# A change to a kernel

A Trainium2 kernel in raw Bass. Each change is traced through the code before it is run; then its result is given, and at the end why.

## The inputs

From the reference program:

~~~python
kernel_name = 'mk_conv_seq_d2_conv_nhwc256_r4_d6868b'
~~~

The reference program's inputs, by name, type and shape:

~~~text
x: float32 [1, 64, 64, 64]
L0_conv_sin_i: float32 [1, 64, 16]
L0_conv_cos_i: float32 [1, 64, 16]
L0_conv_sin_j: float32 [1, 64, 16]
L0_conv_cos_j: float32 [1, 64, 16]
L0_conv_gia: float32 [64]
L0_conv_bia: float32 [64]
L0_conv_gib: float32 [64]
L0_conv_bib: float32 [64]
L0_conv_Wq_i: float32 [64, 64]
L0_conv_Wkv_i: float32 [64, 128]
L0_conv_Wo_i: float32 [64, 64]
L0_conv_bo_i: float32 [64]
L0_conv_gja: float32 [64]
L0_conv_bja: float32 [64]
L0_conv_gjb: float32 [64]
L0_conv_bjb: float32 [64]
L0_conv_Wq_j: float32 [64, 64]
L0_conv_Wkv_j: float32 [64, 128]
L0_conv_Wo_j: float32 [64, 64]
L0_conv_bo_j: float32 [64]
L1_conv_ln1_w: float32 [64]
L1_conv_ln1_b: float32 [64]
L1_conv_in_proj_w: float32 [328, 64]
L1_conv_conv_w: float32 [192, 4]
L1_conv_conv_b: float32 [192]
L1_conv_dt_bias: float32 [8]
L1_conv_A_log: float32 [8]
L1_conv_D_param: float32 [8]
L1_conv_ssm_norm_w: float32 [128]
L1_conv_out_proj_w: float32 [64, 128]
L1_conv_ff_g: float32 [64]
L1_conv_ff_v: float32 [64, 64]
L1_conv_ff_b: float32 [64]
L1_conv_ln2_w: float32 [64]
L1_conv_ln2_b: float32 [64]
L1_conv_fc1_g: float32 [64]
L1_conv_fc1_v: float32 [64, 64]
L1_conv_fc1_b: float32 [64]
L1_conv_fc2_g: float32 [64]
L1_conv_fc2_v: float32 [64, 64]
L1_conv_fc2_b: float32 [64]
~~~

## The kernel

This version passes the check below. Parts that the changes do not touch are left out, as marked.

~~~python
from contextlib import ExitStack
import numpy as np
import concourse.bass as bass
from concourse import mybir
F32 = mybir.dt.float32
ALU = mybir.AluOpType
ACT = mybir.ActivationFunctionType
AX = mybir.AxisListType.X
P = 128
GRID = 64
DIM = 64
HEADS, HD = 4, 16
SSM_H, SSM_P, STATE = 8, 16, 32
INNER = SSM_H * SSM_P
LN_EPS = 1e-5
TILES = GRID // 2
CT = 8
CHUNKS = TILES // CT
# ... lines 19 to 25 stand in the diff
              cos_i=CW, sin_i=CW, w_xbc=INNER + 2 * STATE, tap_a=INNER + 2 * STATE, tap_b=INNER + 2 * STATE,
              w_dt=SSM_H, w_z=2 * P, w_out=2 * P, norm_w=2 * P, ff_vt=DIM, fc1_vt=P, fc2_vt=P,
              ff_v=DIM, fc1_v=DIM, fc2_v=DIM, conv_bx=INNER, dt_bias=SSM_H, a_log=SSM_H, d_par=SSM_H)
COLS = dict(ga_j=1, ba_j=1, gb_j=1, bb_j=1, ga_i=1, ba_i=1, gb_i=1, bb_i=1, bo_j=1, bo_i=1, ln1_w=1,
            ln1_b=1, ln2_w=1, ln2_b=1, ff_g=1, ff_b=1, fc1_g=1, fc1_b=1, fc2_g=1, fc2_b=1, conv_bbc=1)
def offsets(widths):
    at, out = 0, {}
    for name, w in widths.items():
        out[name] = (at, at + w)
# ... lines 35 to 60 stand in the diff
PROJ_STEP = (22, 24, 29, 32, 34)
NORM_STEP = (25, 27, 32, 35, 37)
MLP_STEPS = ((28, 29, 30), (28, 30, 31), (36, 37, 38), (37, 38, 39), (38, 39, 40))
TAIL_STEP = 33
# ... lines 65 to 71 stand in the diff
    steps = {m: [] for m in range(SSM_STEPS)}
    for m in range(TILES // 2 - len(XP_STEP)):
        steps[m].append(("xp", len(XP_STEP) + m))
    for c in range(1, CHUNKS):
        steps[CT * (c - 1) + 2].append(("bc", c))
        steps[CT * (c - 1) + 4].append(("z0", c))
        steps[CT * (c - 1) + 5].append(("z1", c))
    for o in range(len(GROUPS)):
        steps[PROJ_STEP[o]] += [("ms", o), ("op", o)]
        steps[PROJ_STEP[o] + 1].append(("yo", o))
    for o in range(len(GROUPS)):
        for kind, at in zip(("f1", "f2", "fo"), MLP_STEPS[o]):
            steps[at].append((kind, o))
        steps[NORM_STEP[o]].append(("ht", o))
    return before, steps
def ring_plan(order, tail_at, scan_at):
    side, before, held, turn = [], [], [None, None, None], 0
    for r, use in enumerate(order[:tail_at + 2]):
        kind = use[0]
        if use == ("q", 0):
            banks = ()
        elif kind in ("k", "q", "v"):
            banks = (0, 1)
        elif kind in ("xr", "vt", "wo", "yt", "fold"):
            banks = (2,)
        else:
            banks = (turn % (3 if r < scan_at else 2),)
            turn = banks[0] + 1
        side.append(banks[0] if banks else 0)
        before.append([u for u in dict.fromkeys(held[b] for b in banks) if u])
        for b in banks:
            held[b] = use
    return side, before, held[2]
def build(nc, x, consts, params, cols, out):
# ... lines 106 to 112 stand in the diff
    ring_at = {use: r for r, use in enumerate(order)}
    tail_at = ring_at[next(u for m in range(TAIL_STEP, SSM_STEPS) for u in ssm_steps[m])]
    ring_side, ring_before, third_held = ring_plan(order, tail_at, ring_at[ssm_before[0]])
    x_v = x.rearrange("o (u t i) j c -> t i j (o u) c", t=2, i=2)
    x_rows = x.rearrange("o i (h j) c -> h (o i) (j c)", h=2)
    out_v = out.rearrange("o (u t i) j c -> t i j (o u) c", t=2, i=2)
    turned = nc.dram_tensor("attention_j_turned", (GRID, GRID, DIM), F32, kind="Internal").ap()
    turned_w = turned.rearrange("i (m g a k) c -> a m g i k c", m=2, g=CHUNKS, a=2)
    turned_r = turned.rearrange("(u t i) j c -> t i j u c", t=2, i=2)
    with ExitStack() as ctx:
        def sb(name, shape, where=ctx):
            return where.enter_context(nc.sbuf_tensor(name, shape, F32))
        def sem(name):
            return ctx.enter_context(nc.semaphore(name))
        ring = ctx.enter_context(nc.psum_tensor("ring", [P, 3 * CW], F32))
        score = ctx.enter_context(nc.psum_tensor("score", [P, 2 * CW], F32))
# ... lines 129 to 158 left out
        y_t = sb("y_t", [P, 2, CHUNKS, CW])
# ... lines 160 to 182 left out
        v_bd = sb("v_bd", [P, 2, CT * HEADS, 2 * HD], att)
        s_max = sb("s_max", [P, 2, 16], att)
        s_cen = sb("s_cen", [P, 2, 16, GRID], att)
# ... lines 186 to 190 left out
        wo_b = sb("wo_b", [P, CW], att)
        wo_e = sb("wo_e", [P, CW], att)
# ... lines 193 to 217 left out
        dt_tmp = y_t[:, 0, 0:3, :].rearrange("p a n -> p (a n)")[:, 0:5 * TILES * SSM_H].rearrange("p (k n) -> p k n", k=5)
        xth = [ap.rearrange("p (t n) -> p t n", t=4) for ap in (y_t[:, 1, 0, :], y_t[:, 0, 3, :])]
        y_sq = y_t[:, 0, 0:2, :]
        y_n, y_o = y_t[:, 0, 2, :], y_t[:, 0, 3, :]
        flat_back = [back[:, 4 * k:4 * k + 4, :].rearrange("p u n -> p (u n)") for k in range(4)]
        h_t, f_1 = flat_back[0:2], flat_back[2:4]
        rms_r, z_th, f_2, rms_l = y_t[:, 1, 0, :], y_t[:, 1, 1:3, :], y_t[:, 1, 1:3, :], y_t[:, 1, 3, :]
# ... lines 225 to 231 left out
        v_zeroed = sem("v_zeroed")
        sin_signed = sem("sin_signed")
        late_in = sem("late_in")
        mid_in = sem("mid_in")
# ... lines 236 to 271 left out
        s_maxed = sem("s_maxed")
        s_centred = sem("s_centred")
        exped = sem("exped")
# ... lines 275 to 280 left out
        wo_biased = sem("wo_biased")
        wo_exped = sem("wo_exped")
        y_ready = sem("y_ready")
# ... lines 284 to 335 left out
        def drained(eng, use):
            kind, g = use
            signal, count = {
                "xr": (xn_ready, g + 1), "v": (v_copied, g + 1), "k": (rotated, 4 * g + 2), "q": (rotated, 4 * g + 4),
                "vt": (v_ready, 2 * g + 2), "wo": (wo_biased, g + 1), "yt": (y_turned, g + 1),
                "xt": (x1_ready, g + 1), "ut": (u2_ready, g + 1), "bc": (bc_biased, g + 1),
                "z0": (z_ready, 2 * g + 1), "z1": (z_ready, 2 * g + 2), "xp": (dtv_ready, g + 1),
                "ms": (rms_logged, g + 1), "op": (y_normed, g + 1), "yo": (z1_ready, g + 1),
                "ht": (h_ready, g + 1), "f1": (f1_ready, g + 1), "f2": (f2_ready, g + 1),
                "fo": (o_added, g + 1), "fold": (w_out_ready, 1)}[kind]
# ... lines 346 to 387 left out
        def deep(ap, n):
            return ap.unsqueeze(2).broadcast_to([ap.shape[0], ap.shape[1], n])
# ... lines 390 to 398 left out
        def _(sp):
# ... lines 400 to 405 left out
            sp.dma_start(p_sb[:, first:late], params[:, first:late]).then_inc(mid_in, 16)
            sp.dma_start(p_sb[:, late:], params[:, late:]).then_inc(late_in, 16)
            def swap(g, slot):
                sp.wait_ge(rotated, 4 * g + 2 * slot + 2)
                if g >= 1:
                    sp.wait_ge((k_added, q_ready)[slot], g)
                for odd in range(2):
                    sp.dma_start(rot_swap[odd:P:2, slot, :], rot_sin[1 - odd:P:2, slot, :]).then_inc((k_swapped, q_swapped)[slot], 16)
# ... lines 414 to 447 left out
        def _(pe):
            def mm(dst, lhsT, rhs, start=True, stop=True):
                return pe.matmul(dst, lhsT, rhs, start=start, stop=stop, skip_group_check=True)
            def blank(n, cols):
                for _ in range(n):
                    mm(PT[0][:, 0:cols], y_t[:, 1, 3, 0:P], y_t[:, 1, 3, 0:cols])
# ... lines 454 to 458 left out
            blank(4, CW)
            pe.wait_ge(cols_in, 16)
            pe.wait_ge(params_in, 16)
            def biases(d):
                for k, which in enumerate(("ba", "bb", "bb")):
# ... lines 464 to 469 left out
            blank(2, CW)
            pe.wait_ge(ident_in, 16)
            def take(use):
# ... lines 473 to 476 left out
                elif r >= tail_at + 2:
# ... lines 478 to 482 left out
            def att_use(use):
                kind, g = use
                if kind in ("xt", "ut", "xp"):
                    ssm_use(use)
                    return
                dst = take(use)
                d, c = divmod(g, CHUNKS)
                if kind in ("q", "k", "v"):
                    at = DIM * ("q", "k", "v").index(kind)
                    pe.wait_ge(w_scaled, 2 * d + 2)
                    if d == 0:
                        pe.wait_ge(xn_ready, c + 1)
                    else:
                        pe.wait_ge(xi_ready, CHUNKS)
                    for r in range(2):
                        for a in range(2):
                            last = mm(half_of(use, r)[64 * a:64 * a + 64, :], w_att[d][64 * r:64 * r + 64, at:at + DIM],
                                      xn_cols(d, c, r, a))
                elif kind == "xr":
                    pe.wait_ge(ln_done, g + 1)
                    last = turn(dst, xhat[:, g % 2, :])
                elif kind == "vt":
                    pe.wait_ge(v_copied, g + 1)
                    last = turn(dst, v_sb[:, :])
                elif kind == "wo":
                    pe.wait_ge(o_ready, 2 * g + 2)
                    pe.wait_ge(mid_in, 16)
                    last = mm(dst[:, :], par("wo_j" if d == 0 else "wo_i"), o_t[:, g % 2, :])
                elif kind == "yt":
                    pe.wait_ge(y_ready, g + 1)
                    for u in range(2):
                        for k in range(2):
                            last = pe.transpose(dst[:, P * (2 * k + u):P * (2 * k + u) + P],
                                                y_t[:, 0, g, P * (2 * u + k):P * (2 * u + k) + P], cst("ident"))
                elif kind == "fold":
                    pe.wait_ge(out_scaled, 1)
                    for hh in range(2):
                        last = mm(dst[:, DIM * hh:DIM * hh + DIM], w_ops[:, P * hh:P * hh + P], par("ff_vt"))
                last.then_inc(ring_filled, 1)
            def ssm_use(use):
                kind, c = use
                dst = take(use)
                if kind == "xt":
                    pe.wait_ge(y_ready, CHUNKS + c + 1)
                    last = turn(dst, y_t[:, 1, c, :])
                elif kind == "ut":
                    pe.wait_ge(ln_done, CHUNKS + c + 1)
                    last = turn(dst, xhat[:, c % 2, :])
                elif kind == "bc":
                    pe.wait_ge(ut_in[c], 96)
                    pe.wait_ge(ut_here, 2 * c + 2)
                    for half, (w, u) in enumerate(((w_bca, ut_a), (w_bcb, ut_b))):
# ... lines 535 to 539 left out
                elif kind in ("z0", "z1"):
                    hh = int(kind[1])
                    last = mm(dst[:, :], par("w_z")[:, P * hh:P * hh + P], u2[:, c, :])
                elif kind == "xp":
# ... lines 544 to 552 left out
                elif kind == "ms":
# ... lines 554 to 561 left out
                elif kind == "op":
# ... lines 563 to 567 left out
                elif kind == "yo":
                    pe.wait_ge(yo_ready, c + 1)
                    last = turn(dst, y_o[:, in_chunk(c)], (GROUPS[c][1] - GROUPS[c][0]) // 2)
                elif kind == "ht":
                    pe.wait_ge(ln_done, 2 * CHUNKS + c + 1)
                    last = turn(dst, xhat[:, c % 2, :], (GROUPS[c][1] - GROUPS[c][0]) // 2)
                elif kind == "f1":
                    w = in_chunk(c)
                    pe.wait_ge(h_ready, c + 1)
                    last = mm(dst[:, 0:w.stop - w.start], par("fc1_vt"), h_t[side(c)][:, w])
                elif kind == "f2":
                    w = in_chunk(c)
                    pe.wait_ge(f1_ready, c + 1)
                    last = mm(dst[:, 0:w.stop - w.start], par("fc2_vt"), f_1[side(c)][:, w])
                elif kind == "fo":
                    pe.wait_ge(f2_ready, c + 1)
                    last = turn(dst, f_2[:, side(c), in_chunk(c)], (GROUPS[c][1] - GROUPS[c][0]) // 2)
                last.then_inc(ring_filled, 1)
            for use in att_steps[-1]:
                if use == ("k", 0):
                    blank(1, CW // 2)
                if use == ("xr", 1):
                    blank(2, CW // 2)
                att_use(use)
# ... lines 592 to 598 stand in the diff
                    g, u = divmod(n, 2)
                    if u == 0:
                        pe.wait_ge(q_ready, g + 1)
                        pe.wait_ge(k_ready, 2 * g + 2)
                    if n >= 1:
                        pe.wait_ge(s_centred, n)
                    for k in range(2):
                        for m in range(2):
                            at = CW // 2 * u + P * k + GRID * m
                            for a in range(2):
                                for hp in range(2):
                                    rows = slice(64 * a + 32 * hp, 64 * a + 32 * hp + 32)
                                    dst = SCORE[hp][64 * a:64 * a + 64, 256 * k:256 * k + 256]
# ... lines 612 to 617 stand in the diff
                    for hp in range(2):
# ... lines 619 to 625 stand in the diff
                    g, u = divmod(e, 2)
                    pe.wait_ge(p_copied, 2 * e + 2)
                    if u == 0:
                        pe.wait_ge(v_ready, 2 * g + 2)
                    if e >= 1:
                        pe.wait_ge(o_ready, e)
                    else:
                        pe.wait_ge(bias_here, 2)
                    pts = prob_t[:, e % 2, :, :].rearrange("p (hp k r) n -> p hp r k n", hp=2, k=2)
                    for k in range(2):
                        for a in range(2):
                            for h in range(HEADS):
                                mm(OUT[32 * h:32 * h + 32, P * k + GRID * a:P * k + GRID * a + GRID],
                                   v_bd[:, g % 2, 16 * u + 8 * k + 4 * a + h, :], pts[:, h // 2, h % 2, k, GRID * a:GRID * a + GRID])
# ... lines 640 to 646 stand in the diff
            for m in range(SSM_STEPS):
                if m < TILES:
                    pe.wait_ge(a_masked, m + 1)
                    if m >= LAPS:
                        pe.wait_ge(dec_exped, m - LAPS + 1)
                    mm(DEC[m % LAPS][:, :], cst("later"), a_msk[:, m % LAPS, :, :].rearrange("p h t -> p (h t)"))\
                        .then_inc(decayed, 1)
                e = m - 2
                if 0 <= e < TILES:
                    k = e // 4
                    pe.wait_ge(mixed, e + 1)
                    if e % 4 == 0:
                        pe.wait_ge(dtx_ready, 2 * k + 2)
                        pe.wait_ge(x_bd_ready, 2 * k + 2)
                        pe.wait_ge(d_ident_ready, 1)
                        if k >= 2:
                            pe.wait_ge(gated, k - 1)
                    for hh in range(2):
                        at = P * (e % 4) + GRID * hh
                        for term in range(2):
                            for h4 in range(4):
# ... lines 668 to 670 left out
                                last = mm(YT[k % 2][32 * h4:32 * h4 + 32, at:at + GRID], xs, rhs,
                                          start=term == 0, stop=term == 1)
                    last.then_inc(y_summed, 1)
                if m < TILES and m % 4 == 0:
# ... lines 675 to 682 left out
                    for t in range(4):
                        at = GRID * ((m + t) % CT)
                        for s in range(2):
                            rows = slice(STATE * s, STATE * s + STATE)
                            last = mm(GB[k % 2][64 * s:64 * s + 64, GRID * t:GRID * t + GRID],
                                      b_s[rows, c % 2, at:at + GRID], c_s[rows, c % 2, at:at + GRID])
# ... lines 689 to 691 left out
        def wait_ln_turned(eng, m):
            if m < CHUNKS:
                filled(eng, ("xr", m))
            elif m < 2 * CHUNKS:
                filled(eng, ("ut", m - CHUNKS))
# ... lines 697 to 706 left out
        def ln_mean(v, m):
            src = ln_source(m)
            n, w = ln_shape(m)
            v.tensor_reduce(ln_s[:, m, 0:n], groups(src), AX, ALU.add).then_inc(ln_sum, 1)
            v.wait_ge(ln_sum, m + 1)
            v.tensor_scalar(ln_n[:, m, 0:n], ln_s[:, m, 0:n], -1.0 / DIM, None, ALU.mult).then_inc(ln_negmean, 1)
        def ln_centre(v, m):
# ... lines 714 to 716 left out
            v.tensor_tensor(groups(cen[:, m % 2, 0:w]), groups(src), deep(ln_n[:, m, 0:n], DIM), ALU.add).then_inc(ln_centred, 1)
# ... lines 718 to 723 left out
        def ln_vector_b(v, m):
            n, w = ln_shape(m)
            v.wait_ge(ln_squared, m + 1)
            v.tensor_reduce(ln_v[:, m, 0:n], groups(sqr[:, m % 2, 0:w]), AX, ALU.add).then_inc(ln_var, 1)
        def ln_scalar_b(a, m):
            n, w = ln_shape(m)
            a.wait_ge(ln_var, m + 1)
            a.activation(ln_l[:, m, 0:n], ln_v[:, m, 0:n], ACT.Ln, bias=eps_col[:, 0:1], scale=1.0 / DIM).then_inc(ln_log, 1)
            a.wait_ge(ln_log, m + 1)
            a.activation(ln_r[:, m, 0:n], ln_l[:, m, 0:n], ACT.Exp, scale=-0.5).then_inc(ln_rstd, 1)
        def ln_vector_c(v, m):
            n, w = ln_shape(m)
            v.wait_ge(ln_rstd, m + 1)
            if m >= 2:
                wait_ln_turned(v, m - 2)
            v.tensor_tensor(groups(xhat[:, m % 2, 0:w]), groups(cen[:, m % 2, 0:w]), deep(ln_r[:, m, 0:n], DIM), ALU.mult)\
                .then_inc(ln_done, 1)
        def k_sum(engine, g):
# ... lines 742 to 744 left out
            engine.tensor_tensor(in_order(d, k_rot[:, :]), as_made(d, rot_cos[:, 0, :]), as_made(d, rot_swap[:, 0, :]), ALU.add)\
                .then_inc(k_added, 1)
        def q_sum(engine, g):
# ... lines 748 to 750 left out
            engine.tensor_tensor(in_order(d, q_rot[:, g % 2, :]), as_made(d, rot_cos[:, 1, :]), as_made(d, rot_swap[:, 1, :]), ALU.add)\
                .then_inc(q_ready, 1)
        def k_mask(engine, g, r):
            engine.tensor_scalar(k_bd[:, g % 2, r, :], k_rot[:, :], cst("head_mask")[:, r:r + 1], None, ALU.mult).then_inc(k_ready, 1)
        @block.vector
        def _(v):
            v.memset(eps_col[:, 0:1], LN_EPS)
            v.memset(eps_col[:, 1:2], 4 * LN_EPS)
            v.memset(eps_col[:, 2:3], 0.0).then_inc(eps_set, 1)
            v.memset(y_t[:, 1, 3, :], 0.0).then_inc(blank_set, 1)
            v.wait_ge(xa_in[0], 32)
            ln_vector_a(v, 0)
            v.wait_ge(xa_in[1], 32)
            ln_mean(v, 1)
            ln_vector_b(v, 0)
            ln_centre(v, 1)
# ... lines 767 to 773 stand in the diff
            v.wait_ge(params_in, 16)
            def late_weights():
                v.wait_ge(late_in, 16)
                v.wait_ge(cols_in, 16)
                v.tensor_tensor(w_ops[:, :], par("w_out"), par("norm_w"), ALU.mult).then_inc(out_scaled, 1)
                for k, n in enumerate(("ff", "fc1", "fc2")):
                    v.tensor_tensor(nrm_q[:, k, :], par(f"{n}_v"), par(f"{n}_v"), ALU.mult).then_inc(nrm_sq, 1)
                v.wait_ge(nrm_sq, 3)
                v.tensor_reduce(nrm_s[:, :], nrm_q[:, :, :], AX, ALU.add).then_inc(nrm_sum, 1)
                v.tensor_scalar(d_half[:, :], par("d_par"), 0.5, None, ALU.mult).then_inc(d_ready, 1)
                v.tensor_tensor(w_xdt[:, 0:INNER], par("w_xbc")[:, 0:INNER], par("tap_a")[:, 0:INNER], ALU.mult).then_inc(taps_ready, 1)
                v.tensor_copy(w_xdt[:, INNER:INNER + SSM_H], par("w_dt")).then_inc(taps_ready, 1)
                v.tensor_tensor(w_xb[:, :], par("w_xbc")[:, 0:INNER], par("tap_b")[:, 0:INNER], ALU.mult).then_inc(taps_ready, 1)
                v.tensor_tensor(w_bca[:, :], par("w_xbc")[:, INNER:], par("tap_a")[:, INNER:], ALU.mult).then_inc(taps_ready, 1)
                v.tensor_tensor(w_bcb[:, :], par("w_xbc")[:, INNER:], par("tap_b")[:, INNER:], ALU.mult).then_inc(taps_ready, 1)
            def late_scales():
                v.wait_ge(nrm_rs, 1)
                for k, n in enumerate(("ff", "fc1", "fc2")):
# ... lines 792 to 795 left out
                v.tensor_tensor(d_ident[:, :, :], wide(cst("ident2"), SSM_H), deep(d_half[:, :], GRID), ALU.mult)\
# ... lines 797 to 804 left out
            def softplus_b(part):
                T, F = dt_slices(part)
                v.wait_ge(dt_act, 3 * part + 1)
                v.tensor_scalar(F[1], F[0], 1.0, None, ALU.add).then_inc(dt_chain, 1)
                v.wait_ge(dt_chain, 6 * part + 2)
                v.scalar_tensor_tensor(T[3], F[1], -1.0, F[0], ALU.add, ALU.subtract).then_inc(dt_chain, 1)
            def softplus_c(part):
# ... lines 812 to 816 left out
                v.tensor_tensor(T[2], T[2], T[3], ALU.subtract).then_inc(dt_chain, 1)
                v.wait_ge(dt_chain, 6 * part + 5)
                v.scalar_tensor_tensor(T[1], T[0], 0.0, T[2], ALU.max, ALU.add).then_inc(dt_chain, 1)
# ... lines 820 to 824 left out
            def xp_use(n):
                src = filled(v, ("xp", n))[:, 0:2 * (INNER + SSM_H)].rearrange("p (t w) -> p t w", t=2)
                v.wait_ge(y_turned, CHUNKS)
                v.tensor_tensor(xv[:, 2 * n:2 * n + 2, :], src[:, :, 0:INNER], wide(par("conv_bx"), 2), ALU.add).then_inc(xv_ready, 1)
                v.tensor_tensor(dt_tmp[:, 0, 2 * SSM_H * n:2 * SSM_H * (n + 1)].rearrange("p (t h) -> p t h", t=2),
                                src[:, :, INNER:INNER + SSM_H], wide(par("dt_bias"), 2), ALU.add).then_inc(dtv_ready, 1)
            def att_use(use):
                kind, g = use
                if kind in ("k", "q"):
                    slot = ("k", "q").index(kind)
                    filled(v, use)
                    d = g // CHUNKS
                    if g >= 1:
                        v.wait_ge((k_added, q_ready)[slot], g)
                        v.wait_ge((k_swapped, q_swapped)[slot], 32 * g)
                    if d == 1:
                        v.wait_ge(sin_signed, 2)
                        v.wait_ge(late_in, 16)
                    bias = b_att[:, 3 * d + 1 - slot:3 * d + 2 - slot]
                    for dst, table in ((rot_cos, par("cos_" + "ji"[d])), (rot_sin, sin_s[d][:, :])):
                        v.scalar_tensor_tensor(dst[:, slot, :].rearrange("p (t j) -> p t j", j=GRID),
                                               middle(use).rearrange("p (t j) -> p t j", j=GRID), bias, table_of(d, table),
                                               ALU.add, ALU.mult).then_inc(rotated, 1)
                elif kind == "xt":
                    src = filled(v, use)
                    v.wait_ge(x_halved, g + 1)
                    v.scalar_tensor_tensor(x_of(0, g), src[:, :], 0.5, flat_back[g], ALU.mult, ALU.add).then_inc(x1_ready, 1)
                    v.wait_ge(x1_ready, g + 1)
                    ln_vector_a(v, CHUNKS + g)
                elif kind == "xp":
                    xp_use(g)
                elif kind == "fold":
                    src = filled(v, use)
                    for hh in range(2):
                        for s in range(2):
                            last = v.tensor_scalar(w_ofd[:, hh, s, :], src[:, DIM * hh:DIM * hh + DIM],
                                                   cst("sp_mask")[:, s:s + 1], None, ALU.mult)
# ... lines 862 to 880 stand in the diff
                if n == FOLD_STEP + 1:
                    late_scales()
                if n < UNITS:
# ... lines 884 to 916 stand in the diff
                for q in range(CHUNKS):
                    if n == XT_STEP[q] + 1:
                        ln_vector_b(v, CHUNKS + q)
                    if n == UT_STEP[q] - 1:
                        ln_vector_c(v, CHUNKS + q)
                if n == XT_STEP[0] + 1:
                    filled(v, ("vt", ATT_CHUNKS - 1))
                    v.wait_ge(turned_out, 64 * CHUNKS)
                    v.memset(ut_a[64:128, :, :, 0:1], 0.0).then_inc(u_starts, 1)
                    v.memset(ut_b[0:64, :, :, 0:2], 0.0).then_inc(u_starts, 1)
                    v.memset(ut_b[64:128, :, :, 0:3], 0.0).then_inc(u_starts, 1)
                if n == DT_STEP:
                    softplus_a(0)
                if n == DT_STEP + 1:
                    softplus_b(0)
                if n == DT_STEP + 2:
                    softplus_c(0)
            def z_use(use):
# ... lines 935 to 939 left out
                v.scalar_tensor_tensor(z_s[:, c % 2, hh, :, :].rearrange("p t j -> p (t j)"), z_th[:, hh, :], 1.0, src[:, :],
                                       ALU.add, ALU.mult).then_inc(z_ready, 1)
            def bc_silu(c):
# ... lines 943 to 945 left out
                for dst, rows, ready in ((b_s, slice(0, 64), b_ready), (c_s, slice(64, 128), c_ready)):
                    v.scalar_tensor_tensor(dst[:, c % 2, :], b_c[rows, 1, :], 1.0, b_c[rows, 0, :], ALU.add, ALU.mult)\
                        .then_inc(ready, 1)
            def x_silu(k):
                v.wait_ge(xth_ready, k + 1)
                at = xv[:, 4 * k:4 * k + 4, :].rearrange("p t n -> p (t n)")
                v.scalar_tensor_tensor(at, xth[k % 2].rearrange("p t n -> p (t n)"), 1.0, at, ALU.add, ALU.mult)\
# ... lines 953 to 958 left out
            for m in range(SSM_STEPS):
# ... lines 960 to 968 left out
                k, rest = divmod(m - 6, 4)
# ... lines 970 to 977 left out
                for use in ssm_steps[m]:
# ... lines 979 to 981 left out
                    elif kind == "xp":
                        xp_use(c)
                    elif kind == "op":
# ... lines 985 to 989 left out
                        v.tensor_scalar(y_o[:, w], y_n[:, w], nrm_g[:, 0:1], col("ff_b"), ALU.mult, ALU.add).then_inc(yo_ready, 1)
                    elif kind == "yo":
                        x = x_tiles(*GROUPS[c])
                        v.tensor_tensor(x, x, filled(v, use)[:, 0:x.shape[1]], ALU.add).then_inc(z1_ready, 1)
                        v.wait_ge(z1_ready, c + 1)
                        ln_vector_a(v, 2 * CHUNKS + c)
                    elif kind == "f2":
                        w = in_chunk(c)
                        v.tensor_scalar(f_2[:, side(c), w], filled(v, use)[:, 0:w.stop - w.start], nrm_g[:, 2:3], col("fc2_b"),
                                        ALU.mult, ALU.add).then_inc(f2_ready, 1)
                    elif kind == "fo":
                        x = x_tiles(*GROUPS[c])
                        v.tensor_tensor(x, x, filled(v, use)[:, 0:x.shape[1]], ALU.add).then_inc(o_added, 1)
# ... lines 1003 to 1019 left out
                for o in range(len(GROUPS)):
                    if m == NORM_STEP[o] - 1:
                        ln_vector_b(v, 2 * CHUNKS + o)
                        ln_vector_c(v, 2 * CHUNKS + o)
        @block.scalar
        def _(a):
# ... lines 1026 to 1033 left out
            ln_scalar_b(a, 0)
# ... lines 1035 to 1041 left out
            def att_use(use):
                kind, g = use
                if kind == "v":
                    filled(a, use)
                    d = g // CHUNKS
                    if g >= 1:
                        filled(a, ("vt", g - 1))
# ... lines 1049 to 1051 left out
                elif kind == "vt":
# ... lines 1053 to 1055 left out
                    else:
                        a.wait_ge(v_zeroed, 1)
                    for m in range(2):
                        rows = slice(64 * m, 64 * m + 64)
                        a.activation(v_bd[rows, g % 2, :, HD * m:HD * m + HD], src[rows, :].rearrange("p (t d) -> p t d", d=HD),
                                     ACT.Identity).then_inc(v_ready, 1)
                elif kind == "xr":
# ... lines 1063 to 1065 left out
                elif kind == "wo":
                    src = filled(a, use)
                    if g >= 1:
                        a.wait_ge(y_ready, g)
                    bias = col("bo_" + "ji"[g // CHUNKS])
                    e, b = wo_e[:, :], wo_b[:, :]
# ... lines 1072 to 1077 left out
                    a.activation(b, src, ACT.Relu, bias=bias).then_inc(wo_biased, 1)
                elif kind == "ut":
# ... lines 1080 to 1087 left out
                elif kind == "yt":
# ... lines 1089 to 1092 left out
                a.preload_act_table_set("natural_log_exp_and_others")
                a.wait_ge(dt_chain, 6 * part + 1)
                a.activation(dt_fin[:, 0, cols_of], dt_tmp[:, 1, cols_of], ACT.Exp, scale=-1.0).then_inc(dt_act, 1)
            def softplus_b(part):
                cols_of = slice(SSM_H * DT_PARTS[part][0], SSM_H * DT_PARTS[part][1])
                a.wait_ge(dt_chain, 6 * part + 2)
                a.activation(dt_tmp[:, 2, cols_of], dt_fin[:, 1, cols_of], ACT.Ln).then_inc(dt_act, 1)
                a.wait_ge(dt_act, 3 * part + 2)
                a.activation(dt_tmp[:, 4, cols_of], dt_tmp[:, 2, cols_of], ACT.Exp, scale=-1.0).then_inc(dt_act, 1)
            for use in att_steps[-1]:
                if use == ("xr", 1):
                    ln_scalar_a(a, 1)
                    ln_scalar_b(a, 1)
                if use == ("vt", 0):
                    ln_scalar_a(a, 2)
                    a.wait_ge(consts_in, 16)
# ... lines 1109 to 1115 stand in the diff
                    if e >= 2:
                        a.wait_ge(av_done, e - 1)
                    for hp in range(2):
# ... lines 1119 to 1126 stand in the diff
                        a.wait_ge(p_turned, 2 * n - 2)
                    a.activation(prob[:, n % 2, :, :].rearrange("p k n -> p (k n)"),
                                 s_cen[:, n % 2, :, :].rearrange("p h j -> p (h j)"), ACT.Exp).then_inc(exped, 1)
                if 0 <= e < UNITS:
                    a.wait_ge(av_done, e + 1)
                    a.activation(z_log[:, e % 2, :], OUT_Z, ACT.Ln).then_inc(z_logged, 1)
                    a.wait_ge(z_logged, e + 1)
                    if e >= 2:
# ... lines 1135 to 1146 stand in the diff
                    softplus_a(0)
                if n == DT_STEP + 1:
                    softplus_b(0)
                for q in range(CHUNKS):
                    if n == XT_STEP[q]:
                        ln_scalar_a(a, CHUNKS + q)
                    if n == XT_STEP[q] + 1:
                        ln_scalar_b(a, CHUNKS + q)
            def bc_use(c):
                src = filled(a, ("bc", c))
                if c >= 1:
                    a.wait_ge(c_ready, c)
                a.activation(b_c[:, 0, :], src[:, :], ACT.Identity, bias=col("conv_bbc")).then_inc(bc_biased, 1)
                a.wait_ge(bc_biased, c + 1)
                a.activation(b_c[:, 1, :], b_c[:, 0, :], ACT.Tanh, scale=0.5).then_inc(bc_tanh, 1)
            def z_use(use):
# ... lines 1163 to 1188 left out
            for m in range(SSM_STEPS):
# ... lines 1190 to 1194 left out
                for use in ssm_steps[m]:
# ... lines 1196 to 1198 left out
                    elif kind in ("z0", "z1"):
                        z_use(use)
                    elif kind == "ms":
# ... lines 1202 to 1212 left out
                    elif kind == "ht":
# ... lines 1214 to 1216 left out
                    elif kind == "f1":
# ... lines 1218 to 1223 left out
                    elif kind == "yo":
# ... lines 1225 to 1235 left out
                for o, (first, end) in enumerate(GROUPS):
# ... lines 1237 to 1241 left out
                                     y_g[:, first // CT, :, :, :].rearrange("p h t j -> p h (t j)")[:, :, in_chunk(o)],
                                     ACT.Square).then_inc(y_squared, 1)
                    if m == NORM_STEP[o] - 1:
                        ln_scalar_b(a, 2 * CHUNKS + o)
            for o in range(CHUNKS - 2, len(GROUPS)):
                a.wait_ge(o_added, o + 1)
                store(a, o, 1)
        @block.gpsimd
        def _(gp):
            gp.wait_ge(params_in, 16)
            gp.wait_ge(cols_in, 16)
            def scale_weights(d):
                n = "ji"[d]
                gp.tensor_scalar(w_att[d][:, 0:DIM], par(f"wqkv_{n}")[:, 0:DIM], col(f"ga_{n}"), None, ALU.mult).then_inc(w_scaled, 1)
                gp.tensor_scalar(w_att[d][:, DIM:3 * DIM], par(f"wqkv_{n}")[:, DIM:3 * DIM], col(f"gb_{n}"), None, ALU.mult)\
                    .then_inc(w_scaled, 1)
# ... lines 1258 to 1266 stand in the diff
                k_sum(gp, g)
                gp.wait_ge(k_added, g + 1)
                if g >= 2:
                    gp.wait_ge(scored, 2 * (g - 1))
                for r in range(2):
                    k_mask(gp, g, r)
                q_sum(gp, g)
            def copy_xn(q):
                gp.wait_ge(xn_ready, q + 1)
# ... lines 1276 to 1281 stand in the diff
                rotary(g)
                if g < 3:
                    copy_xn(g + 1)
                if g == 2:
                    gp.wait_ge(late_in, 16)
                    gp.tensor_scalar(sin_s[1][:, :], par("sin_i"), cst("swap_sign"), None, ALU.mult).then_inc(sin_signed, 1)
            gp.wait_ge(q_ready, ATT_CHUNKS)
            for q in range(CHUNKS):
                quarter = back[:, 4 * q:4 * q + 4, :].rearrange("p u n -> p (u n)")
                gp.wait_ge(back_in[q], 64)
                gp.tensor_scalar(quarter, quarter, 0.5, -1.0, ALU.mult, ALU.add).then_inc(halved, 1)
                gp.wait_ge(halved, q + 1)
                gp.wait_ge(x_in, 64 * CHUNKS)
                gp.tensor_tensor(quarter, quarter, x_of(0, q), ALU.add).then_inc(x_halved, 1)
            gp.wait_ge(y_ready, ATT_CHUNKS)
            gp.memset(dtx[:, :, :, :, :, :], 0.0).then_inc(ssm_zeroed, 1)
# ... lines 1298 to 1310 left out
            for m in range(SSM_STEPS):
                if m < TILES:
# ... lines 1313 to 1317 left out
                    gp.tensor_tensor(a_msk[:, m % LAPS, :, :], deep(dt_fin[:, 0, SSM_H * m:SSM_H * (m + 1)], GRID),
# ... lines 1319 to 1325 left out
                if m - 2 in SQUARE_STEP[0:CHUNKS - 1]:
# ... lines 1327 to 1329 left out
                    gp.tensor_tensor(y_sq[:, 0, :], y_sq[:, 0, :], y_sq[:, 1, :], ALU.add).then_inc(squares_added, 1)
# ... lines 1331 to 1358 left out
def pack(inp):
# ... lines 1360 to 1370 left out
    for d in "ji":
# ... lines 1372 to 1375 left out
        wo = l0(f"Wo_{d}").reshape(HD, HEADS, DIM).transpose(1, 0, 2).reshape(DIM, DIM)
        put(f"wo_{d}", two(wo).reshape(2, HEADS, HD, P).transpose(1, 0, 2, 3).reshape(P, P))
        at = np.arange(GRID) if d == "j" else np.concatenate([np.tile(np.arange(r, GRID, 2), CT) for r in range(2)])
        put(f"cos_{d}", np.tile(l0(f"cos_{d}")[0].T[:, at], (2 * HEADS, 1)))
        put(f"sin_{d}", np.tile(l0(f"sin_{d}")[0].T[pair][:, at], (2 * HEADS, 1)))
# ... lines 1381 to 1425 left out
~~~

## The check

Each version is built for the chip and then run in the instruction-level simulator with its race detector on. The run must end, and the outputs must be finite and agree with the reference within bounds. A version can fail by a data race, a semaphore race, a deadlock, NaN or inf, wrong values, a read of memory that it has not written, or a refusal by the build. The simulator fills memory that was never written with NaN and refuses most reads of bytes that still belong to an earlier tile.

## Change 1, to the kernel above

~~~diff
--- before.py
+++ after.py
@@ -19,7 +19,7 @@
 CW = CT * GRID
 ATT_CHUNKS = 2 * CHUNKS
 UNITS = 2 * ATT_CHUNKS
-ATT_STEPS = 25
+ATT_STEPS = 26
 CONSTS = dict(ident=P, swap_sign=1, head_mask=2, v_mask=2 * HD, tri=GRID, tri_quarter=GRID,
               later=P, ident2=GRID, mean_bd=P, sp_mask=2)
 PARAMS = dict(wqkv_j=3 * DIM, cos_j=GRID, sin_j=GRID, wqkv_i=3 * DIM, wo_j=P, wo_i=P,
@@ -35,26 +35,30 @@
         at += w
     return out, at
 FOLD_STEP = 4
-XT_STEP = (13, 15, 17, 19)
-UT_STEP = (15, 17, 19, 21)
-XP_STEP = (17, 17, 18, 18, 20, 20, 21, 21)
+XT_STEP = (16, 17, 18, 20)
+UT_STEP = (18, 19, 20, 22)
+XP_STEP = (19, 19, 20, 20, 21, 21, 22, 22)
 def attention_uses():
-    steps = {-1: [("xr", 0), ("k", 0), ("q", 0), ("xr", 1), ("v", 0), ("vt", 0), ("k", 1)]}
+    steps = {-1: ([("xr", 0), ("k", 0), ("q", 0), ("xr", 1), ("v", 0), ("vt", 0)], [], [])}
     for n in range(ATT_STEPS):
         g, odd = divmod(n, 2)
-        if odd:
-            uses = [("wo", g - 1), ("k", g + 2), ("yt", g - 2), ("vt", g + 1)]
+        if n == 0:
+            a, b, c = [("k", 1)], [], []
+        elif n == 1:
+            a, b, c = [("xr", 2), ("q", 1)], [("v", 1)], [("k", 2)]
+        elif n == 2:
+            a, b, c = [("vt", 1), ("xr", 3), ("q", 2)], [("v", 2)], [("k", 3)]
+        elif odd:
+            a, b, c = [("vt", g + 1)], [("q", g + 2)], []
         else:
-            uses = [("q", g + 1), ("v", g + 1)]
-        steps[n] = [(kind, c) for kind, c in uses if 0 <= c < (CHUNKS if kind == "yt" else ATT_CHUNKS)]
-        if n in (0, 2):
-            steps[n].append(("xr", 2 + n // 2))
+            a, b, c = [("wo", g - 2)], [("v", g + 1)], [("k", g + 2), ("yt", g - 3)]
+        a, b, c = ([(kind, k) for kind, k in uses if 0 <= k < (CHUNKS if kind == "yt" else ATT_CHUNKS)] for uses in (a, b, c))
         if n == FOLD_STEP:
-            steps[n].append(("fold", 0))
-    for n in range(ATT_STEPS):
-        steps[n] += [("ut", q) for q in range(CHUNKS) if UT_STEP[q] == n]
-        steps[n] += [("xt", q) for q in range(CHUNKS) if XT_STEP[q] == n]
-        steps[n] += [("xp", k) for k, at in enumerate(XP_STEP) if at == n]
+            c.append(("fold", 0))
+        c += [("ut", q) for q in range(CHUNKS) if UT_STEP[q] == n]
+        c += [("xt", q) for q in range(CHUNKS) if XT_STEP[q] == n]
+        c += [("xp", k) for k, at in enumerate(XP_STEP) if at == n]
+        steps[n] = (a, b, c)
     return steps
 GROUPS = ((0, 8), (8, 16), (16, 24), (24, 28), (28, 32))
 SQUARE_STEP = (20, 22, 27, 31, 33)
@@ -65,7 +69,7 @@
 SSM_STEPS = 41
 LAPS = 3
 SOFTPLUS_STEP = 8
-DT_STEP = 22
+DT_STEP = 23
 DT_PARTS = ((0, 2 * len(XP_STEP)), (2 * len(XP_STEP), TILES))
 def ssm_uses():
     before = [("bc", 0), ("z0", 0), ("z1", 0)]
@@ -106,7 +110,8 @@
     co, n_consts = offsets(CONSTS)
     po, n_params = offsets(PARAMS)
     lo, n_cols = offsets(COLS)
-    att_steps = attention_uses()
+    att_slots = attention_uses()
+    att_steps = {n: [use for slot in att_slots[n] for use in slot] for n in att_slots}
     ssm_before, ssm_steps = ssm_uses()
     order = [u for n in sorted(att_steps) for u in att_steps[n]] + ssm_before \
         + [u for m in range(SSM_STEPS) for u in ssm_steps[m]]
@@ -592,7 +597,7 @@
                 if use == ("vt", 0):
                     pe.wait_ge(mid_in, 16)
                     biases(1)
-                    blank(2, CW // 2)
+                    blank(4, CW // 2)
             pe.wait_ge(consts_in, 16)
             for n in range(ATT_STEPS):
                 if n < UNITS:
@@ -612,6 +617,8 @@
                                     last = mm(dst.rearrange("p (r m j) -> p m r j", r=2, m=2)[:, m], q_rot[rows, g % 2, at:at + GRID],
                                               k_bd[rows, g % 2, :, at:at + GRID])
                     last.then_inc(scored, 1)
+                for use in att_slots[n][0]:
+                    att_use(use)
                 if 1 <= n <= UNITS:
                     e = n - 1
                     pe.wait_ge(exped, e + 1)
@@ -619,7 +626,7 @@
                         if e >= 1:
                             pe.wait_ge(p_copied, 2 * e + hp - 1)
                         turn(PT[hp], prob[:, e % 2, 4 * hp:4 * hp + 4, :].rearrange("p k n -> p (k n)")).then_inc(p_turned, 1)
-                for use in att_steps[n][:1]:
+                for use in att_slots[n][1]:
                     att_use(use)
                 if 1 <= n <= UNITS:
                     e = n - 1
@@ -640,7 +647,7 @@
                     for h in range(HEADS):
                         last = mm(OUT_Z[32 * h:32 * h + 32, :], cst("v_mask"), pts[:, h // 2, h % 2, :, :])
                     last.then_inc(av_done, 1)
-                for use in att_steps[n][1:]:
+                for use in att_slots[n][2]:
                     att_use(use)
             for use in ssm_before:
                 ssm_use(use)
@@ -767,7 +774,6 @@
             ln_vector_c(v, 0)
             v.wait_ge(bias_made, 1)
             v.tensor_copy(b_att[:, 0:3], oz[:, 0:3]).then_inc(bias_here, 1)
-            ln_vector_b(v, 1)
             v.wait_ge(sin_signed, 1)
             v.wait_ge(bias_here, 1)
             v.wait_ge(consts_in, 16)
@@ -862,19 +868,17 @@
                     last.then_inc(w_out_ready, 1)
             for use in att_steps[-1]:
                 att_use(use)
-                if use == ("k", 0):
+                if use == ("q", 0):
+                    ln_vector_b(v, 1)
                     ln_vector_c(v, 1)
-                if use == ("q", 0):
                     v.wait_ge(xa_in[2], 32)
                     ln_vector_a(v, 2)
                     k_sum(v, 0)
                     v.wait_ge(k_added, 1)
                     k_mask(v, 0, 1)
                     q_sum(v, 0)
-                    ln_vector_b(v, 2)
                     v.wait_ge(bias_made, 2)
                     v.tensor_copy(b_att[:, 3:6], oz[:, 3:6]).then_inc(bias_here, 1)
-            ln_vector_c(v, 2)
             for n in range(ATT_STEPS):
                 if n == FOLD_STEP - 1:
                     late_weights()
@@ -884,33 +888,37 @@
                     v.wait_ge(scored, n + 1)
                     sc = score[:, :].rearrange("p (h j) -> p h j", j=GRID)
                     v.tensor_reduce(s_max[:, n % 2, :], sc, AX, ALU.max).then_inc(s_maxed, 1)
-                    v.wait_ge(s_maxed, n + 1)
-                    if n >= 2:
-                        v.wait_ge(exped, n - 1)
-                    v.tensor_tensor(s_cen[:, n % 2, :, :], sc, deep(s_max[:, n % 2, :], GRID), ALU.subtract)\
-                        .then_inc(s_centred, 1)
-                g, odd = divmod(n, 2)
-                if not odd and 0 <= g - 2 < ATT_CHUNKS:
-                    c = g - 2
-                    v.wait_ge(wo_biased, c + 1)
-                    v.scalar_tensor_tensor(y_t[:, c // CHUNKS, c % CHUNKS, :], wo_e[:, :], 1.0, wo_b[:, :], ALU.min, ALU.add)\
-                        .then_inc(y_ready, 1)
-                for use in att_steps[n]:
-                    if use[0] in ("k", "q"):
-                        att_use(use)
-                e = n - 1
+                e = n - 2
                 if 0 <= e < UNITS:
                     g, u = divmod(e, 2)
                     v.wait_ge(z_inverted, e + 1)
                     if u == 0 and g >= 2:
                         filled(v, ("wo", g - 2))
                     v.tensor_tensor(o_t[:, g % 2, CW // 2 * u:CW // 2 * (u + 1)], OUT, z_inv[:, e % 2, :], ALU.mult).then_inc(o_ready, 1)
+                if n < UNITS:
+                    v.wait_ge(s_maxed, n + 1)
+                    if n >= 2:
+                        v.wait_ge(exped, n - 1)
+                    v.tensor_tensor(s_cen[:, n % 2, :, :], sc, deep(s_max[:, n % 2, :], GRID), ALU.subtract)\
+                        .then_inc(s_centred, 1)
+                if n == 1:
+                    ln_vector_b(v, 3)
+                for use in att_steps[n]:
+                    if use[0] in ("k", "q"):
+                        att_use(use)
+                    if use == ("q", 1):
+                        ln_vector_c(v, 3)
                 if n == 0:
+                    ln_vector_b(v, 2)
+                    ln_vector_c(v, 2)
                     v.wait_ge(xa_in[3], 32)
                     ln_vector_a(v, 3)
-                if n == 1:
-                    ln_vector_b(v, 3)
-                    ln_vector_c(v, 3)
+                g, odd = divmod(n, 2)
+                if odd and 0 <= g - 2 < ATT_CHUNKS:
+                    c = g - 2
+                    v.wait_ge(wo_biased, c + 1)
+                    v.scalar_tensor_tensor(y_t[:, c // CHUNKS, c % CHUNKS, :], wo_e[:, :], 1.0, wo_b[:, :], ALU.min, ALU.add)\
+                        .then_inc(y_ready, 1)
                 for use in att_steps[n]:
                     if use[0] not in ("k", "q"):
                         att_use(use)
@@ -1109,7 +1117,6 @@
                     a.wait_ge(k_added, 1)
                     a.activation(k_bd[:, 0, 0, :], k_rot[:, :], ACT.Identity, scale=cst("head_mask")[:, 0:1]).then_inc(k_ready, 1)
                 att_use(use)
-            ln_scalar_b(a, 2)
             for n in range(ATT_STEPS):
                 e = n - 1
                 if 0 <= e < UNITS:
@@ -1119,8 +1126,11 @@
                         a.wait_ge(p_turned, 2 * e + hp + 1)
                         a.activation(prob_t[:, e % 2, 4 * hp:4 * hp + 4, :].rearrange("p k n -> p (k n)"), PT[hp], ACT.Identity)\
                             .then_inc(p_copied, 1)
-                if n % 2 == 0 and 1 <= n // 2 < ATT_CHUNKS:
-                    att_use(("vt", n // 2))
+                for use in att_steps[n]:
+                    if use[0] in ("vt", "v", "wo", "xr"):
+                        att_use(use)
+                if n == 1:
+                    ln_scalar_b(a, 3)
                 if n < UNITS:
                     a.wait_ge(s_centred, n + 1)
                     if n >= 2:
@@ -1135,12 +1145,11 @@
                         a.wait_ge(o_ready, e - 1)
                     a.activation(z_inv[:, e % 2, :], z_log[:, e % 2, :], ACT.Exp, scale=-1.0).then_inc(z_inverted, 1)
                 for use in att_steps[n]:
-                    if use[0] != "vt":
+                    if use[0] not in ("vt", "v", "wo", "xr"):
                         att_use(use)
                 if n == 0:
+                    ln_scalar_b(a, 2)
                     ln_scalar_a(a, 3)
-                if n == 1:
-                    ln_scalar_b(a, 3)
                 if n == FOLD_STEP:
                     late_weights()
                 if n == DT_STEP:
@@ -1258,9 +1267,6 @@
             scale_weights(0)
             gp.wait_ge(consts_in, 16)
             gp.tensor_scalar(sin_s[0][:, :], par("sin_j"), cst("swap_sign"), None, ALU.mult).then_inc(sin_signed, 1)
-            gp.memset(v_bd[:, :, :, :], 0.0).then_inc(v_zeroed, 1)
-            gp.wait_ge(mid_in, 16)
-            scale_weights(1)
             def rotary(g):
                 if g >= 2:
                     gp.wait_ge(k_ready, 2 * g)
@@ -1276,6 +1282,9 @@
                 gp.tensor_copy(xn_i[:, :, :].rearrange("p i (h k) -> p k h i", h=2)[:, 4 * q:4 * q + 4], xn_j[:, 4 * q:4 * q + 4, :, :])\
                     .then_inc(xi_ready, 1)
             copy_xn(0)
+            gp.wait_ge(mid_in, 16)
+            scale_weights(1)
+            gp.memset(v_bd[:, :, :, :], 0.0).then_inc(v_zeroed, 1)
             copy_xn(1)
             gp.wait_ge(k_ready, 2)
             for g in range(1, ATT_CHUNKS):
~~~

### Trace

1. Hunks, in the diff's order.
 - ATT_STEPS goes from 25 to 26.
 - XT, UT and XP steps move, and `attention_uses` returns three slots per step. This changes the ring order, and with it banks 0 to 2 through `ring_plan`.
 - DT_STEP goes from 22 to 23.
 - `att_steps` becomes the flattened slots.
 - The PE gets `blank(4, ...)`, and its slots now sit after the scores, after the PT transposes and after AV.
 - Vector: `ln_vector_b/c` for 1, 2 and 3 move. `o_t` moves from e = n-1 to e = n-2 and comes before `s_cen`. The `y_t` write moves to odd steps.
 - Scalar: `v`, `wo`, `xr` move to just after the PT copies, where `vt` already stood, and `ln_scalar_b(2)`, `ln_scalar_b(3)` move.
 - GpSimd: `scale_weights(1)` and the `v_bd` memset move after `copy_xn(0)`.

2. Flattened order, first trips. Step -1 gives xr0, k0, q0, xr1, v0, vt0. Step 0 gives k1. Step 1 gives xr2, q1 | v1 | k2. Step 2 gives vt1, xr3, q2 | v2 | k3. Step 3 gives vt2 | q3. Step 4 gives wo0 | v3 | k4, fold. The `rotated` counts in `drained` (4g+2 for k, 4g+4 for q) need k and q to alternate. The order k0 q0 k1 q1 k2 q2 k3 q3 k4 does so, and the vector loop takes k and q uses in that order.

3. Banks from `ring_plan`. The line `elif kind in ("xr", "vt", "wo", "yt", "fold"): banks = (2,)` puts xr0, xr1, vt0, xr2, vt1, xr3, vt2 one after another in bank 2. `before.append([u for u in dict.fromkeys(held[b] for b in banks) if u])` therefore gives these predecessors: xr1 after xr0, vt0 after xr1, xr2 after vt0, vt1 after xr2, xr3 after vt1, vt2 after xr3. Banks 0 and 1 run k0, v0, k1, q1, v1, k2, q2, v2, k3.

4. Step -1: does moving `ln_vector_b(1)` and `ln_vector_c(1)` after q0 block anything? The PE reaches xr1 only after q0 and waits `ln_done` 2. Scalar runs `ln_scalar_a(1)` at its own xr1, after xr0, which needs nothing later. `ln_scalar_b(1)` waits `ln_var` 2, which the vector gives after q0. Then `ln_rstd` 2 releases `ln_vector_c(1)`. No cycle here.

5. GpSimd's moved memset: scalar vt0 waits `v_zeroed` 1. GpSimd first does `copy_xn(0)`, which waits `xn_ready` 1 from xr0, then `mid_in`, then the memset. None of these waits on vt0. `w_scaled` 4 is first needed by d = 1, that is q4 at step 5. `copy_xn(1)` waits xr1, which precedes vt0 on scalar. The chain is acyclic.

6. Step 0. The PE scores unit 0 and issues k1, whose bank predecessor v0 is drained on scalar. Vector does `s_max`, `s_cen` 0, k1, then `ln_vector_b(2)`, which waits `ln_squared` 3 from scalar's vt0 place. `ln_vector_c(2)` waits `ln_rstd` 3 from scalar's `ln_scalar_b(2)` after exp 0. Then `ln_vector_a(3)` feeds `ln_scalar_a(3)`. `ln_done` reaches 3.

7. Step 1. The PE scores unit 1 on `s_centred` 1. xr2 needs `ln_done` 3 and vt0 drained (`v_ready` 2). q1 needs k1 drained (`rotated` 6). Both were given in earlier steps. The PT transposes of unit 0 raise `p_turned` to 2. Scalar copies them, then takes xr2, and takes v1 after the PE issues it (q1 drained, `rotated` 8). Then `ln_scalar_b(3)` waits `ln_var` 4, which vector gave before q1. `ln_vector_c(3)` follows and `ln_done` becomes 4. AV 0 and k2 (v1 drained, `v_copied` 2) complete. `xn_ready` is 3, `v_ready` is 2, `p_turned` is 2 and `exped` reaches 2.

8. Step 2 on the PE. Score 2 runs once `q_ready` 2 and `k_ready` 4 arrive from GpSimd's `rotary(1)`. Then `for use in att_slots[n][0]: att_use(use)` runs vt1, xr3, q2, and only afterwards come the transposes under `if 1 <= n <= UNITS` that raise `p_turned` for e = 1. vt1 waits `v_copied` 2 and xr2 drained (`xn_ready` 3), so it is issued. xr3's bank predecessor is vt1, and `drained` gives `"vt": (v_ready, 2 * g + 2)`, so the count is `v_ready` 4. Who gives increments 3 and 4?

9. The two increments per chunk stand in scalar's vt branch: `ACT.Identity).then_inc(v_ready, 1)` over m = 0, 1. vt0 gave 2, and vt1 must give the other two. In scalar's step 2 the order is: e = 1, then `for hp in range(2)` with `a.wait_ge(p_turned, 2 * e + hp + 1)`, which is `p_turned` >= 3, then the copies, and only then `for use in att_steps[n]: if use[0] in ("vt", "v", "wo", "xr")`, which reaches vt1. `p_turned` 3 is the first transpose of unit 1.

10. So the PE, at xr3, waits for scalar's vt1. Scalar, ahead of vt1, waits for the PE's PT transpose, which the PE issues after xr3. The Trainium skill's architecture page states that each engine has its own instruction stream and synchronizes with the others only through semaphores, so neither stream can step over its blocked wait. In the code before, vt1 was issued in step 1 after its transposes, and xr3 in step 2 after step 2's transposes. The cycle is therefore new.

11. Could the wait at xr3 be absent? Part of `take` is left out, and its wait on `ring_before` is not printed. Yet `ring_before` exists to list the predecessors, `drained(eng, use)` supplies counts for them, and xr1 and vt0 already rely on such a wait in bank 2. Without it, xr3 would overwrite vt1 in PSUM before scalar reads it. Either reading is a fault, and the wait is by far the likelier form.

12. Remaining places. At step 3 vt2 needs `xn_ready` 4 and `v_copied` 3, both from scalar's step 2, and later slot-a sets hold only one bank-2 use. `o_t` at e = n-2 comes before `s_cen` n. The PE's AV of e waits `o_ready` e, that is vector's step e+1, while AV e itself runs in PE step e+1. That is consistent. `wo` g at step 2g+4 needs `o_ready` 2g+2, which vector makes at step 2g+3. `y_t` follows at step 2g+5, and chunk 7 falls at 19, within 26.

13. Ranking. The cycle at step 2 depends only on program order and not on timing, and it comes long before any output. The forecast is that the run stops with PE waiting on `v_ready` 4 and scalar waiting on `p_turned` 3, vector and GpSimd stalling behind them.

Verdict before the run: it deadlocks (chance of passing: 4 in 100).

### Result

The version deadlocked.

~~~text
DeadlockException: Deadlock detected!
simulate(): machine quiescent with 7 timeline(s) still parked — deadlock:
  Core 0: PE waits for ACT, ACT waits for PE.
  Core 0: PE is stuck at I-420 (EventSemaphore, just before kernel.py:461): v_ready (Sem145) is 2 and must be >= 4. ACT I-3365 (Activation, kernel.py:1068) would add 1, but comes 3 instructions after I-3360, where ACT is stuck; 13 more instructions would add to it.
  Core 0: ACT is stuck at I-3360 (Activation, kernel.py:1127): p_turned (Sem150) is 2 and must be >= 3. PE I-437 (Matmult, kernel.py:461) would add 1, but comes 14 instructions after I-420, where PE is stuck; 29 more instructions would add to it.
  Core 0: SP is stuck at I-79 (EventSemaphore, just before kernel.py:418): rotated (Sem138) is 10 and must be >= 12. DVE I-2605 (TensorScalarPtr, kernel.py:851) would add 1, but comes 1 instruction after I-2604, where DVE is stuck; 21 more instructions would add to it.
  Core 0: PL is stuck at I-4067 (EventSemaphore, just before kernel.py:758): q_swapped (Sem140) is 64 and must be >= 96. SP I-80 (DMACopy, kernel.py:418) would add 16, but comes 1 instruction after I-79, where SP is stuck; 11 more instructions would add to it.
  Core 0: DVE is stuck at I-2604 (EventSemaphore, just before kernel.py:851): ring_filled (Sem137) is 12 and must be >= 14. PE I-424 (Matmult, kernel.py:461) would add 1, but comes 4 instructions after I-420, where PE is stuck; 107 more instructions would add to it.
~~~

## Trying a fix

Steps 8 to 10 found this cycle. PE I-420 is the wait of xr3 for `v_ready` 4, standing at 2; ACT I-3360 is the wait for `p_turned` 3, standing at 2. The repair must issue xr3 after unit 1's transposes, yet before k3, which needs `xn_ready` 4.

~~~diff
--- before.py
+++ after.py
@@ -48,5 +48,5 @@
             a, b, c = [("xr", 2), ("q", 1)], [("v", 1)], [("k", 2)]
         elif n == 2:
-            a, b, c = [("vt", 1), ("xr", 3), ("q", 2)], [("v", 2)], [("k", 3)]
+            a, b, c = [("vt", 1), ("q", 2)], [("xr", 3), ("v", 2)], [("k", 3)]
         elif odd:
             a, b, c = [("vt", g + 1)], [("q", g + 2)], []
~~~

With xr3 in the second slot, unit 1's transposes precede its wait, so scalar can copy them and drain vt1. q2 needs only k2 drained, already shown by `rotated` 10, and k and q still alternate. The ring order is rebuilt from the same slots, so its counts follow. Later first slots hold one bank-2 use, drained a step earlier. The risk is a race or deadlock in the moved XT, UT and XP steps, which the first fault hid. Chance of passing: 77 in 100.

The patched version passed the check.

The run confirms that the cycle is gone; the patched version was not run on a chip. The cause's "must issue xr3 after unit 1's transposes" is too strong: draining vt1 on ACT before its PT copies would likely also break the cycle. "q2 needs only k2 drained" holds for its banks; PE also waits for `w_scaled` 2 and `xn_ready` 3. The patch cures the fault and gives up xr3's place ahead of the transposes. The other hunks were not tested alone.

## Why change 1 failed

The case turns on one rule: a PE use that waits for its bank's earlier use to be drained may not stand ahead of PE work that the draining engine waits for first. The rule comes from the code's program order and semaphores. Before the change, xr3 followed step 2's transposes, so its wait for vt1 to be drained could not hold them back. The Trainium skill's hang page lists unsatisfiable waits as a cause of hangs, so a chip would hang too (not run).

The trace in hindsight. Steps 8 to 10 decided it. Step 5 is false where it says "`w_scaled` 4 is first needed by d = 1, that is q4 at step 5": k4 has d = 1 and stands in step 4, as step 2 of the trace itself lists. The conclusion there does not change, since the waits before `scale_weights(1)` still do not depend on vt0. Step 11 rested on the left-out body of `take`; the message settles that PE does wait there. The patched version passed, so the moved XT, UT and XP steps hid no second fault that the check finds.

To carry over. When uses of a shared PSUM bank are moved ahead of other PE work, check for each successive pair in that bank whether the engine that drains the first use must, before that drain, pass a wait that PE satisfies only after issuing the second.
